# Moving the last u2 addition to GpSimd and reordering the ScalarE, VectorE and TensorE schedules of the adaLN/FFN kernel

A Trainium2 kernel in raw Bass, reviewed for correctness before it was run.

## The reference

~~~python
import numpy as np
import jax
import jax.numpy as jnp
def _softmax(x, axis=-1):
    return jax.nn.softmax(x, axis=axis)
def _gelu(x):
    return jax.nn.gelu(x, approximate=True)
def _silu(x):
    return jax.nn.silu(x)
def _sigmoid(x):
    return jax.nn.sigmoid(x)
def _layernorm(x, axis=-1, eps=1e-05):
    m = jnp.mean(x, axis=axis, keepdims=True)
    v = jnp.var(x, axis=axis, keepdims=True)
    return (x - m) / jnp.sqrt(v + eps)
def _scatter_add(tgt, idx, src, axis=0):
    return tgt.at[idx].add(src)
def _segment_sum(src, seg, n):
    return jax.ops.segment_sum(src, seg, n)
kernel_name = 'mk_adaln_ffn_d1_seqx_r8_30df48'
def setup_inputs(seed: int=0):
    np.random.seed(seed)
    _w = jnp.asarray
    def _rec_inputs():
        import jax
        import jax.numpy as jnp
        _rk = jax.random.key(seed)
        x = -7.109e-05 + 0.9999 * jax.random.normal(jax.random.fold_in(_rk, 1), (8, 128, 512), jnp.float32)
        _lenS = 128 - jax.random.randint(jax.random.fold_in(_rk, 7), (8,), 0, max(1, 128 // 4) + 1, jnp.int32)
        _lenS2 = 128 - jax.random.randint(jax.random.fold_in(_rk, 8), (8,), 0, max(1, 128 // 4) + 1, jnp.int32)
        itok_B_0_15 = jax.random.randint(jax.random.fold_in(_rk, 11), (8,), 0, 16, jnp.int32)
        return (x, itok_B_0_15)
    x, itok_B_0_15 = _rec_inputs()
    def _L0_cond_setup():
        import jax, jax.numpy as jnp
        import numpy as np
        SCALING = 16.0 / 16
        key = jax.random.key(seed)
        k1, k2, k3, k4, k5 = jax.random.split(key, 5)
        B, S, D_IN, D_OUT, R, N_ADPT = (8, 256, 512, 512, 16, 16)
        x = jax.random.normal(k1, (B, S, D_IN), dtype=jnp.float32)
        adapter_indices = jax.random.randint(k2, (B,), 0, N_ADPT, dtype=jnp.int32)
        W = jax.random.normal(k3, (D_IN, D_OUT), dtype=jnp.float32) * 0.02
        lora_A = jax.random.normal(k4, (N_ADPT, D_IN, R), dtype=jnp.float32) * 0.02
        lora_B = jax.random.normal(k5, (N_ADPT, R, D_OUT), dtype=jnp.float32) * 0.02
        return {'x': x, 'adapter_indices': adapter_indices, 'W': W, 'lora_A': lora_A, 'lora_B': lora_B}
    _L0_cond_all = _L0_cond_setup()
    _L0_cond_in = {k: v for k, v in _L0_cond_all.items() if k in ('W', 'lora_A', 'lora_B')}
    del _L0_cond_all
    def _L0_ffn_setup():
        import jax, jax.numpy as jnp
        import numpy as np
        BATCH, TOK, DIM, OUT = (4, 256, 512, 512)
        E, R, TOP_K = (8, 16, 2)
        SCALING = 16.0 / R
        key = jax.random.key(seed)
        ks = jax.random.split(key, 6)
        return {'x': jax.random.normal(ks[0], (BATCH, TOK, DIM), dtype=jnp.float32), 'W_base': jax.random.normal(ks[1], (OUT, DIM), dtype=jnp.float32) / np.sqrt(DIM), 'b_base': jax.random.normal(ks[2], (OUT,), dtype=jnp.float32) * 0.01, 'W_gate': jax.random.normal(ks[3], (E, DIM), dtype=jnp.float32) * 0.01, 'A': jax.random.normal(ks[4], (E, R, DIM), dtype=jnp.float32) / np.sqrt(DIM), 'B': jax.random.normal(ks[5], (OUT, OUT // OUT * R * 0 + R), dtype=jnp.float32)[None].repeat(E, 0) * 0.0 + jax.random.normal(ks[5], (E, OUT, R), dtype=jnp.float32) * 0.02}
    _L0_ffn_all = _L0_ffn_setup()
    _L0_ffn_in = {k: v for k, v in _L0_ffn_all.items() if k in ('W_base', 'b_base', 'W_gate', 'A', 'B')}
    del _L0_ffn_all
    return {'x': x, 'itok_B_0_15': itok_B_0_15, 'L0_cond_W': _L0_cond_in['W'], 'L0_cond_lora_A': _L0_cond_in['lora_A'], 'L0_cond_lora_B': _L0_cond_in['lora_B'], 'L0_ffn_W_base': _L0_ffn_in['W_base'], 'L0_ffn_b_base': _L0_ffn_in['b_base'], 'L0_ffn_W_gate': _L0_ffn_in['W_gate'], 'L0_ffn_A': _L0_ffn_in['A'], 'L0_ffn_B': _L0_ffn_in['B']}
def reference(x, itok_B_0_15, L0_cond_W, L0_cond_lora_A, L0_cond_lora_B, L0_ffn_W_base, L0_ffn_b_base, L0_ffn_W_gate, L0_ffn_A, L0_ffn_B):
    import jax
    import jax.numpy as jnp
    def _L0_cond_ref(x, adapter_indices, W, lora_A, lora_B):
        import jax, jax.numpy as jnp
        import numpy as np
        SCALING = 16.0 / 16
        base_out = jnp.einsum('bsi,io->bso', x, W)
        A = lora_A[adapter_indices]
        Bm = lora_B[adapter_indices]
        xr = jnp.einsum('bsi,bir->bsr', x, A)
        lora_out = jnp.einsum('bsr,bro->bso', xr, Bm)
        return base_out + lora_out * SCALING
    def _L0_ffn_ref(x, W_base, b_base, W_gate, A, B):
        import jax, jax.numpy as jnp
        import numpy as np
        BATCH, TOK, DIM, OUT = (4, 256, 512, 512)
        E, R, TOP_K = (8, 16, 2)
        SCALING = 16.0 / R
        result = jnp.einsum('bnd,od->bno', x, W_base) + b_base
        logits = jnp.einsum('bnd,ed->bne', x, W_gate)
        probs = jax.nn.softmax(logits.astype(jnp.float32), axis=-1)
        top_p, top_i = jax.lax.top_k(probs, TOP_K)
        top_p = top_p / jnp.sum(top_p, axis=-1, keepdims=True)
        top_p = top_p.astype(x.dtype)
        route_w = jnp.sum(jax.nn.one_hot(top_i, E, dtype=x.dtype) * top_p[..., None], axis=-2)
        h = jnp.einsum('bnd,erd->bner', x, A)
        hw = h * route_w[..., None]
        delta = jnp.einsum('bner,eor->bno', hw, B)
        return result + delta * SCALING
    x = x + _L0_ffn_ref(_L0_cond_ref(x, itok_B_0_15, L0_cond_W, L0_cond_lora_A, L0_cond_lora_B), L0_ffn_W_base, L0_ffn_b_base, L0_ffn_W_gate, L0_ffn_A, L0_ffn_B)
    return x
_drawn_inputs = setup_inputs
def setup_inputs(seed=0):
    import zlib
    import numpy as np
    out = dict(_drawn_inputs(seed))
    spreads = {}
    factors = {'L0_ffn_b_base': 6.242, 'L0_ffn_W_gate': 7.537}
    for name, (base, spread) in spreads.items():
        noise = np.random.default_rng([zlib.crc32(name.encode()), seed]).standard_normal(out[name].shape)
        drawn = base * np.exp(spread * noise) if base else spread * noise
        out[name] = jnp.asarray(drawn.astype(out[name].dtype))
    for name, factor in factors.items():
        out[name] = (out[name] * factor).astype(out[name].dtype)
    return out
~~~

## The kernel before

This version passed the check below.

Parts that the change does not touch are left out, as marked.

~~~python
from contextlib import ExitStack
import concourse.bass as bass
from concourse import mybir
F32 = mybir.dt.float32
F32R = mybir.dt.float32r
U32 = mybir.dt.uint32
ALU = mybir.AluOpType
ACT = mybir.ActivationFunctionType
P = 128
NT = 8
D = 512
KC = D // P
R = 16
NA = 16
E = 8
ER = E * R
GH = E + ER
WIDE = GH + D
HALF = D // 2
LEFT = GH + HALF
OWN = R + LEFT
TOP = 2
PAIRS = NT // 2
SEVEN = (2, 3)
X5, X3, C01, C23, X4 = range(5)
SUM1, SUM6, SUM7 = range(3)
Q = 64
ONES = 3 * R
ROWS = ONES + 2
COLS = Q + ROWS
FIRST = D - P
UNSPLIT = KC - 1
WARM_UPS = 24
X_EARLY = 4
DMA = 16
def adaln_ffn_kernel(nc, x_t, itok, fold_in, lora, ffn_b, bias, out):
    ctx = ExitStack()
    with ctx:
        def sb(name, shape, dt=F32):
            return ctx.enter_context(nc.sbuf_tensor(name, shape, dt))
        def sem(name):
            return ctx.enter_context(nc.semaphore(name))
# ... lines 43 to 104 left out
        bank = [ctx.enter_context(nc.psum_tensor(f"bank{i}", [P, 512], F32)) for i in range(8)]
# ... lines 106 to 134 left out
        m5_copied, m4_copied, right_a_copied = sem("m5_copied"), sem("m4_copied"), sem("right_a_copied")
        e_done, z_done, u1_done, u2_done = sem("e_done"), sem("z_done"), sem("u1_done"), sem("u2_done")
        last_right_done = sem("last_right_done")
        cl_summed, cl_plus_i, cl_hi_done, cl_lo_done = sem("cl_summed"), sem("cl_plus_i"), sem("cl_hi_done"), sem("cl_lo_done")
# ... lines 139 to 144 left out
        left_done, xa_hi_done, xa_done, t1_done, xa_t_done = (
            sem("left_done"), sem("xa_hi_done"), sem("xa_done"), sem("t1_done"), sem("xa_t_done"))
        lg_done, lz_done, gate_step, diff_done, exp_done, hw_done = (
            sem("lg_done"), sem("lz_done"), sem("gate_step"), sem("diff_done"), sem("exp_done"), sem("hw_done"))
        t2_done, hw_hi_done, hw_lo_done = sem("t2_done"), sem("hw_hi_done"), sem("hw_lo_done")
        zl_done, zr_done, yl_done, yr_done, out_stored = (
# ... lines 151 to 169 left out
        def left(t):
            return left_bank[t % 4]
        def right(t):
            return right_bank[t % 2][:, 0:HALF]
        def quarters(x, q):
            return x[:, 2 * q:2 * q + 2].rearrange("p t (h c) n -> p (t h) (c n)", h=2)
        def xd(x, q):
            return quarters(x, SEVEN.index(q))[:, 0:3]
        def xd_chunk(x, q, which, c):
            return xd(x, q)[:, which, c * P:(c + 1) * P]
        def xd_free(q):
            return 2 * SEVEN.index(q) + 1
        def mix(q):
            return part(x_flat, 2 * q * D, 3, HALF)
        def la_slot(q):
# ... lines 185 to 189 left out
        GATE = slice(R, R + E)
        H = slice(R + E, R + GH)
        OUT_LEFT = slice(R + GH, OWN)
        LORA_LEFT = slice(R, OWN)
        A_RIGHT = slice(R, R + HALF)
        A_GH = slice(R + HALF, OWN)
        A_GATE = slice(R + HALF, R + HALF + E)
        A_H = slice(R + HALF + E, OWN)
        GH_COLS = slice(R, R + GH)
# ... lines 199 to 263 left out
        def gpsimd_program(pool):
            _, adapters = nc.values_load_multi_w_load_instructions(
                itok[0:1, :], engines=[mybir.EngineType.Pool], min_val=0, max_val=NA - 1)
            for b in range(NT):
                pool.dma_start(lora_raw[:, b, :], lora[bass.ds(adapters[b], 1), :, :].rearrange("a p c -> (a p) c")).then_inc(lora_loaded, DMA)
            nc.gpsimd.memset(ident[:], 0.0).then_inc(ident_zero, 1)
            pool.wait_ge(ident_zero, 1)
            nc.gpsimd.affine_select(out=ident[:], in_=ident[:], compare_op=ALU.not_equal, fill=1.0, base=0,
                                    pattern=[[-1, P]], channel_multiplier=1).then_inc(ident_ready, 1)
            nc.gpsimd.iota(expert_id[:], pattern=[[1, E]], base=0, channel_multiplier=0,
                           allow_small_or_imprecise_dtypes=True).then_inc(const_ready, 1)
            nc.gpsimd.memset(xa_rows[:], 0.0).then_inc(const_ready, 1)
            pool.wait_ge(const_ready, 2)
            for h in range(2):
                nc.gpsimd.memset(xa_rows[:, :, h * Q + ONES:h * Q + ROWS], 1.0).then_inc(const_ready, 1)
            pool.wait_ge(const_ready, 4)
            nc.gpsimd.memset(bw_rows[:, 1].bitcast(F32), 0.0).then_inc(odd_zeros, 1)
            pool.wait_ge(odd_zeros, 1)
            pool.wait_ge(even_zeros, 1)
            def split_la(t):
                if t >= 2:
                    pool.wait_ge(left_done, t - 1)
                nc.gpsimd.tensor_copy(cl_hi[:, :, a_cols(t)], raw_la(t)).then_inc(la_hi_done, 1)
                pool.wait_ge(la_hi_done, t + 1)
                nc.gpsimd.tensor_tensor(cl_lo[:, :, a_cols(t)], raw_la(t), cl_hi[:, :, a_cols(t)].bitcast(F32),
                                        ALU.subtract).then_inc(la_lo_done, 1)
                pool.wait_ge(la_lo_done, t + 1)
            def sum_x(q):
                x, k = quarters(x_raw, q), SEVEN.index(q)
                pool.wait_ge(x_loaded[2 * q], DMA)
                pool.wait_ge(x_loaded[2 * q + 1], DMA)
                pool.wait_ge(x_lo_done, 2 * k + 2)
                nc.gpsimd.tensor_tensor(x_mix[k][:, SUM1], x[:, 0], x[:, 3], ALU.add).then_inc(x_mixed[k], 1)
                nc.gpsimd.tensor_tensor(x_mix[k][:, SUM6], x[:, 2], x[:, 0], ALU.subtract).then_inc(x_mixed[k], 1)
                nc.gpsimd.tensor_tensor(x_mix[k][:, SUM7], x[:, 1], x[:, 3], ALU.subtract).then_inc(x_mixed[k], 1)
            def sum_x_inner(q):
                x, k = quarters(x_raw, q), SEVEN.index(q)
                pool.wait_ge(x_mixed[k], 3)
                nc.gpsimd.tensor_tensor(x[:, 1:3], x[:, 1:3], x[:, 0:4:3], ALU.add).then_inc(x_summed[k], 1)
            def split_la_pair(q):
                a, b, k, slot = 2 * q, 2 * q + 1, SEVEN.index(q), la_slot(q)
                flat = lora_raw[:].rearrange("p t n -> p (t n)")
                whole, first = 2 * KC * R, a * 2 * KC * R
                inner = flat[:, first + 2 * R:first + 2 * R + 2 * (whole - 2 * R)].rearrange(
                    "p (w s) -> p w s", w=2)[:, :, 0:2 * R].rearrange("p w (c r) -> p w c r", c=2)
                outer = flat[:, first:first + 2 * (whole + 2 * R)].rearrange(
                    "p (w s) -> p w s", w=2)[:, :, 0:2 * R].rearrange("p w (c r) -> p w c r", c=2)
                pool.wait_ge(left_done, 2 * SEVEN[0] - 1 + q % 2)
                nc.gpsimd.tensor_tensor(la_diff[:], outer, inner, ALU.subtract).then_inc(la_diff_done, 1)
                nc.gpsimd.tensor_copy(c_hi[:, X5:C01 + 1:2, :, slot], inner).then_inc(la_hi_done, 1)
                pool.wait_ge(la_diff_done, k + 1)
                nc.gpsimd.tensor_copy(c_hi[:, X3:X4 + 1:3, :, slot], la_diff[:]).then_inc(la_hi_done, 1)
                pool.wait_ge(la_hi_done, a + 1)
                nc.gpsimd.tensor_tensor(c_lo[:, X5:C01 + 1:2, :, slot], inner, c_hi[:, X5:C01 + 1:2, :, slot].bitcast(F32),
                                        ALU.subtract).then_inc(la_lo_done, 1)
                pool.wait_ge(la_hi_done, b + 1)
                nc.gpsimd.tensor_tensor(c_lo[:, X3:X4 + 1:3, :, slot], la_diff[:], c_hi[:, X3:X4 + 1:3, :, slot].bitcast(F32),
                                        ALU.subtract).then_inc(la_lo_done, 1)
                pool.wait_ge(la_lo_done, b + 1)
            pool.wait_ge(lora_loaded, NT * DMA)
            split_la(0)
            split_la(1)
            sum_x(2)
            sum_x_inner(2)
            split_la(2)
            sum_x(3)
            split_la(3)
            split_la_pair(2)
            sum_x_inner(3)
            split_la_pair(3)
        def scalar_program(act):
            act.dma_start(w_raw[:, 0, FIRST:D + GH], fold_in[0, :, FIRST:D + GH]).then_inc(w_first_loaded, DMA)
            nc.scalar.activation(table_warm[:], nc.const_aps.tensor(0.0, [P, 1], F32), ACT.Exp)
            act.wait_ge(w_first_loaded, DMA)
            for m in range(KC):
                act.wait_ge(wa_loaded[m], DMA)
                nc.scalar.copy(wt_hi[:, m, :], raw_wt(m)).then_inc(w_hi_done, 1)
                act.wait_ge(wb_loaded[m], DMA)
                if m == 0:
                    nc.scalar.copy(wg_hi[:, 0, LEFT:], w_raw[:, 0, D + LEFT:]).then_inc(w_hi_done, 1)
                else:
                    nc.scalar.copy(wg_hi[:, m, :], raw_wg(m)).then_inc(w_hi_done, 1)
            nc.scalar.copy(wg_hi[:, 0, 0:GH], raw_gh(0)).then_inc(gh0_hi_done, 1)
            def split_x(t):
                act.wait_ge(x_loaded[t], DMA)
                nc.scalar.copy(x_hi[:, t], x_raw[:, t]).then_inc(x_hi_done, 1)
            split_x(0)
            split_x(1)
            act.wait_ge(bias_loaded, DMA)
            nc.scalar.copy(bias_hi[:], bias_raw[:]).then_inc(bias_hi_done, 1)
            act.wait_ge(lora_loaded, NT * DMA)
            for h in range(2):
                nc.scalar.copy(lb(lb_hi, h), raw_lb(h)).then_inc(lb_hi_done, 1)
            act.wait_ge(ffn_b_loaded, DMA)
# ... lines 358 to 385 left out
            def split_x_inner(q):
                act.wait_ge(x_summed[SEVEN.index(q)], 1)
                nc.scalar.copy(quarters(x_hi, q)[:, 1:3], quarters(x_raw, q)[:, 1:3]).then_inc(x_hi_done, 1)
            def split_xd(q):
                act.wait_ge(x_mixed[SEVEN.index(q)], 3)
                act.wait_ge(lg_done, xd_free(q))
                nc.scalar.copy(xd(x_hi, q), x_mix[SEVEN.index(q)]).then_inc(xd_hi_done, 1)
            def split_cs(which, n):
                act.wait_ge(cs_summed, n)
                nc.scalar.copy(cs_hi[:, which], cs_raw[which]).then_inc(cs_hi_done, 1)
            act.wait_ge(x3_summed, 1)
            nc.scalar.copy(c_hi[:, X3, :, A_RIGHT], x3_raw).then_inc(x3_hi_done, 1)
# ... lines 398 to 404 left out
            def copy_xa_t(q):
# ... lines 406 to 408 left out
                nc.scalar.copy(xa_t[0:COLS, q % 2, :], t1_bank[0:COLS, 0:P]).then_inc(xa_t_done, 1)
            def exp_top(t):
                act.wait_ge(diff_done, t + 1)
                nc.scalar.activation(top_exp[:, t % 2], top_diff[:, t % 2], ACT.Exp,
                                     accum_out=top_sum[:, t % 2]).then_inc(exp_done, 1)
            def split_hw(t):
# ... lines 415 to 417 left out
                nc.scalar.copy(hw_hi[:, t % 2, :], t2_bank[:, 0:P]).then_inc(hw_hi_done, 1)
            def copy_left(t):
                act.wait_ge(zl_done, t + 1)
                nc.scalar.copy(y_out[:, t, y_of_left_bank(t)], left(t)[:, in_left_bank(t)]).then_inc(yl_done, 1)
            def copy_right(t):
                act.wait_ge(zr_done, t + 1)
                nc.scalar.copy(y_out[:, t, y_of_right_bank(t)], right(t)).then_inc(yr_done, 1)
            def copy_m5(q):
                act.wait_ge(m5_done, SEVEN.index(q) + 1)
                act.wait_ge(x_lo_done, 2 * q + 2)
                nc.scalar.copy(mix(q)[:, 1], left(2 * q)[:, A_RIGHT]).then_inc(m5_copied, 1)
            def copy_m4(q):
                act.wait_ge(m4_done, SEVEN.index(q) + 1)
                nc.scalar.copy(mix(q)[:, 0], left(2 * q + 1)[:, OUT_LEFT]).then_inc(m4_copied, 1)
            def copy_right_a(q):
                act.wait_ge(xa_done, 2 * q + 1)
                nc.scalar.copy(mix(q)[:, 2], left(2 * q)[:, A_RIGHT]).then_inc(right_a_copied, 1)
            copy_xa_t(0)
            split_x_inner(2)
            exp_top(0)
            exp_top(1)
            act.wait_ge(x4_lo_done, 1)
            nc.scalar.mul(c_lo[:, X3, :, A_GH], c_lo[:, X4, :, GH_COLS].bitcast(F32), -1.0).then_inc(x3_gh_done, 1)
            split_hw(0)
            split_cs(SUM1, 2)
            split_hw(1)
            split_xd(2)
            copy_xa_t(1)
            act.wait_ge(x3_lo_done, 1)
            copy_left(0)
            copy_left(1)
            exp_top(2)
            copy_right(0)
            copy_right(1)
            exp_top(3)
            copy_m5(2)
            copy_m4(2)
            split_hw(2)
            split_cs(SUM7, 4)
            copy_right_a(2)
            split_hw(3)
            act.wait_ge(x_loaded[6], DMA)
            act.wait_ge(x_loaded[7], DMA)
            split_x_outer(3)
            split_x_inner(3)
            copy_xa_t(2)
            split_cs(SUM6, 1)
            copy_left(2)
            exp_top(4)
            copy_right(2)
            copy_left(3)
            copy_right(3)
            exp_top(5)
            copy_m5(3)
            copy_m4(3)
            split_hw(4)
            split_xd(3)
            copy_right_a(3)
            split_hw(5)
            copy_xa_t(3)
            exp_top(6)
            copy_left(4)
            copy_right(4)
            exp_top(7)
            copy_left(5)
            copy_right(5)
            split_hw(6)
            split_hw(7)
            copy_left(6)
            copy_left(7)
            act.wait_ge(yl_done, NT)
            act.dma_start(out[NT - 1, :, 0:HALF], y_out[:, NT - 1, 0:HALF]).then_inc(out_stored, DMA)
        def vector_program(dve):
            nc.vector.memset(bw_rows[:, 0].bitcast(F32), 0.0).then_inc(even_zeros, 1)
            def lo(out, raw, hi, done):
                nc.vector.tensor_tensor(out, raw, hi.bitcast(F32), ALU.subtract).then_inc(done, 1)
            dve.wait_ge(wb_loaded[0], DMA)
            nc.vector.tensor_copy(wg_hi[:, 0, GH:LEFT], w_raw[:, 0, D + GH:D + LEFT]).then_inc(wb_left_hi_done, 1)
            dve.wait_ge(wb_left_hi_done, 1)
            for m in range(KC):
                dve.wait_ge(w_hi_done, 2 * m + 1)
                lo(wt_lo[:, m, :], raw_wt(m), wt_hi[:, m, :], w_lo_done)
                dve.wait_ge(w_hi_done, 2 * m + 2)
                lo(wg_lo[:, m, wg_cols(m)], raw_wg(m), wg_hi[:, m, wg_cols(m)], w_lo_done)
            dve.wait_ge(gh0_hi_done, 1)
            lo(wg_lo[:, 0, 0:GH], raw_gh(0), wg_hi[:, 0, 0:GH], gh0_lo_done)
            def split_x(t):
                dve.wait_ge(x_hi_done, t + 1)
                lo(x_lo[:, t], x_raw[:, t], x_hi[:, t], x_lo_done)
            split_x(0)
            split_x(1)
# ... lines 509 to 519 left out
            for i in range(2):
                dve.wait_ge(cl_summed, i + 1)
                diag = bank[i][:, GH + i * P:GH + (i + 1) * P]
                nc.vector.tensor_tensor(diag, diag, ident[:], ALU.add).then_inc(cl_plus_i, 1)
            for i in range(KC):
                split_left(i)
            dve.wait_ge(cr_summed, 2)
            for n in range(2):
                diag = bank[5][:, n * (HALF + P):n * (HALF + P) + P]
                add = nc.vector.tensor_tensor(diag, diag, ident[:], ALU.add)
            add.then_inc(cr_plus_i, 1)
            dve.wait_ge(cr_hi_done, 1)
            lo(cr_lo[:].rearrange("p c n -> p (c n)"), bank[4][:], cr_hi[:].rearrange("p c n -> p (c n)"), cr_lo_done)
# ... lines 533 to 537 left out
            dve.wait_ge(b22_raw_done, 1)
            nc.vector.tensor_tensor(x3_raw, b12, raw_b22, ALU.subtract).then_inc(x3_summed, 1)
            dve.wait_ge(c01_raw_done, 2)
            nc.vector.tensor_tensor(cs_raw[SUM6], b12, b11, ALU.add).then_inc(cs_summed, 1)
            dve.wait_ge(bw_hi_done, 1)
            lo(bw_lo[:, HALF:], bwl_bank[:, 0:LEFT], bw_hi[:, HALF:], bw_lo_done)
            dve.wait_ge(bw_hi_done, 2)
            lo(bw_lo[:, 0:HALF], bwr_bank[:, 0:HALF], bw_hi[:, 0:HALF], bw_lo_done)
            nc.vector.tensor_tensor(cs_raw[SUM1], b22, b11, ALU.add).then_inc(cs_summed, 1)
            split_x(3)
            for n in (1, 0):
                nc.vector.tensor_tensor(x4_raw[:, n], bank[2 + n][:, 0:LEFT], raw_c01[:, n], ALU.subtract).then_inc(x4_summed, 1)
                nc.vector.tensor_tensor(cs_raw[SUM7][:, n], bank[2 + n][:, GH:LEFT], raw_b22[:, n], ALU.add).then_inc(cs_summed, 1)
            def split_x_outer(q):
                dve.wait_ge(x_hi_done, 2 * q + 1)
# ... lines 553 to 556 left out
            def split_xd(q):
                dve.wait_ge(xd_hi_done, SEVEN.index(q) + 1)
                lo(xd(x_lo, q), x_mix[SEVEN.index(q)], xd(x_hi, q), xd_lo_done)
            def split_cs(which, n):
                dve.wait_ge(cs_hi_done, n)
                lo(cs_lo[:, which], cs_raw[which], cs_hi[:, which], cs_lo_done)
            def sum_z(q):
                k = SEVEN.index(q)
                dve.wait_ge(right_a_copied, k + 1)
                nc.vector.tensor_tensor(mix(q)[:, 2], mix(q)[:, 2], left(2 * q + 1)[:, OUT_LEFT], ALU.subtract).then_inc(z_done, 1)
            def sum_e(q):
                k = SEVEN.index(q)
                dve.wait_ge(m5_copied, k + 1)
                dve.wait_ge(m4_copied, k + 1)
                nc.vector.tensor_tensor(mix(q)[:, 0], mix(q)[:, 0], mix(q)[:, 1], ALU.subtract).then_inc(e_done, 1)
            def seed_u(q):
                k = SEVEN.index(q)
                dve.wait_ge(e_done, k + 1)
                dve.wait_ge(m1_done, k + 1)
                dve.wait_ge(yr_done, 2 * q - 1)
                nc.vector.tensor_tensor(right(2 * q), first_bank[:, M1_COLS], mix(q)[:, 0], ALU.add).then_inc(u1_done, 1)
                dve.wait_ge(u1_done, k + 1)
                dve.wait_ge(z_done, k + 1)
                dve.wait_ge(yr_done, 2 * q)
                nc.vector.tensor_tensor(right(2 * q + 1), right(2 * q), mix(q)[:, 2], ALU.add).then_inc(u2_done, 1)
            def sum_u1(q):
                k = SEVEN.index(q)
                dve.wait_ge(e_done, k + 1)
                dve.wait_ge(m1_done, k + 1)
                nc.vector.tensor_tensor(mix(q)[:, 0], first_bank[:, M1_COLS], mix(q)[:, 0], ALU.add).then_inc(u1_done, 1)
            def sum_u2(q):
                k = SEVEN.index(q)
                dve.wait_ge(u1_done, k + 1)
                dve.wait_ge(z_done, k + 1)
                nc.vector.tensor_tensor(mix(q)[:, 2], mix(q)[:, 2], mix(q)[:, 0], ALU.add).then_inc(u2_done, 1)
            steps = [0]
            def step(instruction):
                instruction.then_inc(gate_step, 1)
                steps[0] += 1
                dve.wait_ge(gate_step, steps[0])
            def split_xa(t):
                q = t // 2
                dve.wait_ge(left_done, t + 1)
                if q >= 2:
                    dve.wait_ge(t1_done, q - 1)
                cols = la_slot(q) if q in SEVEN else a_cols(t)
                xa = left(t)[:, cols].unsqueeze(1).broadcast_to([P, 2, R])
                at = t % 2 * Q
                rows = xa_rows[:, q % 2, at:at + ONES].rearrange("p (n r) -> p n r", n=3)
                nc.vector.tensor_copy(rows[:, 0:2, :].bitcast(F32R), xa).then_inc(xa_hi_done, 1)
                dve.wait_ge(xa_hi_done, t + 1)
                nc.vector.tensor_tensor(rows[:, 2, :].bitcast(F32R), xa[:, 0, :], rows[:, 0, :], ALU.subtract).then_inc(xa_done, 1)
            def split_hw(t):
                dve.wait_ge(hw_hi_done, t + 1)
                if t >= 2:
                    dve.wait_ge(zr_done, t - 1)
                lo(hw_lo[:, t % 2, :], t2_bank[:, 0:P], hw_hi[:, t % 2, :], hw_lo_done)
            def gate(t):
# ... lines 615 to 617 left out
                dve.wait_ge(lg_done, t // 2 + 1)
                step(nc.vector.max(top_val[:, n], logits))
                nc.vector.tensor_scalar(top_diff[:, n], top_val[:, n, 0:TOP], top_val[:, n, 0:1], None,
                                        ALU.subtract).then_inc(diff_done, 1)
                step(nc.vector.max_index(top_idx[:, n], top_val[:, n], logits))
                step(nc.vector.tensor_tensor(onehot[:, n], expert_id[:].unsqueeze(1).broadcast_to([P, TOP, E]),
                                             top_idx[:, n, 0:TOP].unsqueeze(2).broadcast_to([P, TOP, E]), ALU.is_equal))
                dve.wait_ge(exp_done, t + 1)
                nc.vector.reciprocal(top_rcp[:, n], top_sum[:, n])
                step(nc.vector.tensor_tensor(weighted[:, n], onehot[:, n],
                                             top_exp[:, n].unsqueeze(2).broadcast_to([P, TOP, E]), ALU.mult))
                step(nc.vector.tensor_tensor(route[:, n], weighted[:, n, 0, :], weighted[:, n, 1, :], ALU.add))
                if t >= 2:
                    dve.wait_ge(t2_done, t - 1)
                nc.vector.scalar_tensor_tensor(out=hw[:, n].rearrange("p (e r) -> p e r", e=E), in0=h,
                                               scalar=top_rcp[:, n], in1=route[:, n].unsqueeze(2).broadcast_to([P, E, R]),
                                               op0=ALU.mult, op1=ALU.mult).then_inc(hw_done, 1)
            dve.wait_ge(const_ready, 4)
            split_xa(0)
            split_xa(1)
            dve.wait_ge(x3_hi_done, 1)
            lo(c_lo[:, X3, :, A_RIGHT], x3_raw, c_hi[:, X3, :, A_RIGHT], x3_lo_done)
            dve.wait_ge(x4_hi_done, 1)
            lo(c_lo[:, X4, :, LORA_LEFT], x4_raw, c_hi[:, X4, :, LORA_LEFT], x4_lo_done)
            split_x_outer(2)
            gate(0)
            gate(1)
            split_x_inner(2)
            split_xa(2)
            split_hw(0)
            split_xa(3)
            split_hw(1)
            split_cs(SUM1, 1)
            gate(2)
            gate(3)
            sum_e(2)
            split_xa(4)
            split_hw(2)
            split_xa(5)
            split_hw(3)
            sum_z(2)
            split_x_outer(3)
            split_x_inner(3)
            split_xd(2)
            gate(4)
            gate(5)
            split_hw(4)
            seed_u(2)
            split_cs(SUM7, 2)
            sum_e(3)
            split_xa(6)
            split_cs(SUM6, 3)
            split_xa(7)
            split_hw(5)
            sum_z(3)
            split_xd(3)
            gate(6)
            gate(7)
            split_hw(6)
            sum_u1(3)
            split_hw(7)
            sum_u2(3)
            dve.wait_ge(zr_done, NT - 1)
            nc.vector.tensor_tensor(y_out[:, NT - 2, 0:HALF], right(NT - 2), mix(3)[:, 0], ALU.add).then_inc(last_right_done, 1)
            dve.wait_ge(u2_done, len(SEVEN))
            dve.wait_ge(zr_done, NT)
            nc.vector.tensor_tensor(y_out[:, NT - 1, HALF:], right(NT - 1), mix(3)[:, 2], ALU.add).then_inc(last_right_done, 1)
        def tensor_program(pe):
            def product(out, a_hi, a_lo, b_hi, b_lo, first, last):
                nc.tensor.matmul(out, a_hi, b_hi, start=first, stop=False, skip_group_check=True)
                nc.tensor.matmul(out, a_hi, b_lo, start=False, stop=False, skip_group_check=True)
                return nc.tensor.matmul(out, a_lo, b_hi, start=False, stop=last, skip_group_check=True)
            def fold_pass(m, w, wg):
                cols = slice(GH, LEFT) if m == 0 else slice(0, LEFT)
                for i in range(UNSPLIT if m == 0 else KC):
                    rows = slice(i * P, (i + 1) * P)
                    nc.tensor.matmul(bank[i][:, cols], w[:, m, rows], wg[:, m, cols],
                                     start=False, stop=False, skip_group_check=True)
                    nc.tensor.matmul(fold_right(i), w[:, m, rows], wg[:, m, LEFT:],
                                     start=False, stop=False, skip_group_check=True)
            def Left(t, chunks):
                pe.wait_ge(x_lo_done, t + 1)
                pe.wait_ge(la_lo_done, t + 1)
                if t < 2:
                    pe.wait_ge(c01_raw_done, t + 1)
                if t == 2:
                    pe.wait_ge(cs_summed, 4)
                if t >= 4:
                    pe.wait_ge(yl_done, t - 3)
                for c in chunks:
                    if t == 0:
                        pe.wait_ge(cl_lo_done, c + 1)
                    mm = product(left(t)[:, own_cols(t)], x_hi[:, t, c, :], x_lo[:, t, c, :],
                                 cl_hi[:, c, own_cols(t)], cl_lo[:, c, own_cols(t)], c == 0, False)
                if chunks[-1] == KC - 1:
                    mm.then_inc(left_done, 1)
            def Right(t, chunks):
                if t >= 2 and chunks[0] == 0:
                    pe.wait_ge(yr_done, t - 1)
                if t < 2:
                    pe.wait_ge(cs_summed, t + 1)
                if t == 1:
                    pe.wait_ge(b22_raw_done, 1)
                for c in chunks:
                    if t == 0:
                        pe.wait_ge(cr_lo_done, c // 2 + 1)
                    b_hi = cr_hi[:, c, :] if c < 2 else c_hi[:, X5, c - 2, A_RIGHT]
                    b_lo = cr_lo[:, c, :] if c < 2 else c_lo[:, X5, c - 2, A_RIGHT]
                    product(right(t), x_hi[:, t, c, :], x_lo[:, t, c, :], b_hi, b_lo, c == 0, False)
            def seven_left(t, c0, which, q, first):
                own = la_own(q)
                for c in range(2):
                    mm = product(left(t)[:, own], x_hi[:, t if which in (X5, X3) else 2 * q + 1, c0 + c, :],
                                 x_lo[:, t if which in (X5, X3) else 2 * q + 1, c0 + c, :],
                                 c_hi[:, which, c, own], c_lo[:, which, c, own], first and c == 0, False)
                return mm
            def M5(q):
                pe.wait_ge(x_lo_done, 2 * q + 2)
                pe.wait_ge(la_lo_done, 2 * q + 2)
                pe.wait_ge(yl_done, 2 * q - 3)
                if q == SEVEN[0]:
                    pe.wait_ge(cr_lo_done, 2)
                    pe.wait_ge(x5_hi_gh_moved, DMA)
                    pe.wait_ge(x5_lo_gh_moved, DMA)
                seven_left(2 * q, 2, X5, q, True).then_inc(m5_done, 1)
            def M4(q):
                pe.wait_ge(yl_done, 2 * q - 2)
                if q == SEVEN[0]:
                    pe.wait_ge(x4_lo_done, 1)
                seven_left(2 * q + 1, 2, X4, q, True).then_inc(m4_done, 1)
            def M3(q):
                if q == SEVEN[0]:
                    pe.wait_ge(x3_lo_done, 1)
                    pe.wait_ge(x3_gh_done, 2)
                pe.wait_ge(m5_copied, SEVEN.index(q) + 1)
                seven_left(2 * q, 0, X3, q, False).then_inc(left_done, 1)
            def M2(q):
                pe.wait_ge(m4_copied, SEVEN.index(q) + 1)
                seven_left(2 * q + 1, 0, C01, q, False).then_inc(left_done, 1)
            def seven_right(out, q, which, done, seeded):
                pe.wait_ge(xd_lo_done, SEVEN.index(q) + 1)
                if q == SEVEN[0]:
                    pe.wait_ge(cs_lo_done, done)
                for c in range(2):
                    mm = product(out, xd_chunk(x_hi, q, which, c), xd_chunk(x_lo, q, which, c),
                                 cs_hi[:, which, c, :], cs_lo[:, which, c, :], c == 0 and not seeded, False)
                return mm
            def M1(q):
                seven_right(first_bank[:, M1_COLS], q, SUM1, 1, False).then_inc(m1_done, 1)
            def M7(q):
                if q == SEVEN[0]:
                    pe.wait_ge(u2_done, 1)
                pe.wait_ge(yr_done, 2 * q - 1)
                seven_right(right(2 * q), q, SUM7, 2, q == SEVEN[0])
            def M6(q):
                pe.wait_ge(yr_done, 2 * q)
                seven_right(right(2 * q + 1), q, SUM6, 3, q == SEVEN[0])
            def T1(q):
                pe.wait_ge(xa_done, 2 * q + 2)
                if q == 0:
                    pe.wait_ge(ident_ready, 1)
                    pe.wait_ge(const_ready, 4)
                    pe.wait_ge(cs_summed, 3)
                if q - 1 in SEVEN:
                    pe.wait_ge(u1_done, SEVEN.index(q - 1) + 1)
                if q >= 1:
                    pe.wait_ge(xa_t_done, q)
                nc.tensor.transpose(t1_bank[0:COLS, 0:P], xa_rows[:, q % 2, 0:COLS], ident[:]).then_inc(t1_done, 1)
            def Lora_left(q):
                pe.wait_ge(xa_t_done, q + 1)
                if q == 0:
                    pe.wait_ge(even_zeros, 1)
                    pe.wait_ge(odd_zeros, 1)
                    pe.wait_ge(bias_rows_loaded, 8 * DMA)
                pe.wait_ge(bw_loaded[q], 6 * DMA)
                if q in SEVEN:
                    pe.wait_ge(right_a_copied, SEVEN.index(q) + 1)
                    pe.wait_ge(z_done, SEVEN.index(q) + 1)
                for t in (2 * q, 2 * q + 1):
                    cols = slice(0, LEFT) if seven_a(t) else slice(HALF, WIDE)
                    mm = nc.tensor.matmul(left(t)[:, LORA_LEFT], xa_t[0:COLS, q % 2, :], bw_rows[0:COLS, t % 2, q, cols],
                                          start=False, stop=False, skip_group_check=True)
                mm.then_inc(lg_done, 1)
            def Lora_right(q, tiles):
                for t in tiles:
                    cols = slice(HALF + GH, WIDE) if seven_a(t) else slice(0, HALF)
                    mm = nc.tensor.matmul(right(t), xa_t[0:COLS, q % 2, :], bw_rows[0:COLS, t % 2, q, cols],
                                          start=False, stop=False, skip_group_check=True)
                mm.then_inc(lz_done, 1)
            def T2(t):
                pe.wait_ge(hw_done, t + 1)
                if t == 0:
                    pe.wait_ge(bw_lo_done, 2)
# ... lines 811 to 813 left out
            def Delta(t):
# ... lines 815 to 821 left out
                def in_right():
                    cols = y_of_right_bank(t)
                    product(right(t), hw_hi[:, t % 2, :], hw_lo[:, t % 2, :],
                            ffn_b_hi[:, cols], ffn_b_lo[:, cols], False, True).then_inc(zr_done, 1)
                if t == NT - 1:
# ... lines 827 to 876 left out
            for m in range(KC):
                b_hi, b_lo = lb_hi[:, m].rearrange("p h q r -> p (h q r)"), lb_lo[:, m].rearrange("p h q r -> p (h q r)")
                product(bwl_bank[:, 0:LEFT], b_hi, b_lo, wg_hi[:, m, 0:LEFT], wg_lo[:, m, 0:LEFT], m == 0, m == KC - 1)
                mm = product(bwr_bank[:, 0:HALF], b_hi, b_lo, wg_hi[:, m, LEFT:], wg_lo[:, m, LEFT:], m == 0, m == KC - 1)
            mm.then_inc(bw_summed, 1)
            ALL = (0, 1, 2, 3)
            Left(0, ALL)
            Left(1, ALL)
            Right(0, ALL)
            T1(0)
            Right(1, ALL)
            Lora_left(0)
            Lora_right(0, (0, 1))
            Left(2, ALL)
            T2(0)
            Left(3, ALL)
            T2(1)
            Delta(0)
            T1(1)
            Delta(1)
            Lora_left(1)
            M5(2)
            M4(2)
            M3(2)
            T2(2)
            M2(2)
            Right(2, ALL)
            T2(3)
            T1(2)
            Right(3, ALL)
            Lora_left(2)
            Lora_right(1, (2, 3))
            Delta(2)
            Delta(3)
            M5(3)
            M4(3)
            M1(2)
            T2(4)
            M3(3)
            M2(3)
            M7(2)
            T2(5)
            T1(3)
            M6(2)
            Lora_left(3)
            Lora_right(2, (4, 5))
            Delta(4)
            M1(3)
            Delta(5)
            M7(3)
            T2(6)
            M6(3)
            Lora_right(3, (6, 7))
            T2(7)
            Delta(6)
            Delta(7)
        sync_program(nc.sync)
        scalar_program(nc.scalar)
        tensor_program(nc.tensor)
        vector_program(nc.vector)
        gpsimd_program(nc.gpsimd)
def kernel(x, itok_B_0_15, L0_cond_W, L0_cond_lora_A, L0_cond_lora_B, L0_ffn_W_base, L0_ffn_b_base,
           L0_ffn_W_gate, L0_ffn_A, L0_ffn_B):
    import numpy as np
    import concourse.bacc as bacc
    from concourse.bass_utils import run_bass_kernel_spmd
    a = np.asarray
    def chunked(w):
        return a(w).reshape(KC, P, -1)
    fold_in = np.concatenate([chunked(a(L0_cond_W).T), chunked(a(L0_ffn_W_gate).T),
                              chunked(a(L0_ffn_A).reshape(ER, D).T), chunked(a(L0_ffn_W_base).T)], axis=2)
    lora_a = a(L0_cond_lora_A).reshape(NA, KC, P, R).transpose(0, 2, 1, 3).reshape(NA, P, KC * R)
    lora_b = a(L0_cond_lora_B).transpose(0, 2, 1).reshape(NA, KC, P, R).transpose(0, 2, 1, 3).reshape(NA, P, KC * R)
    arrays = {
        "x_t": a(x).reshape(NT, P, KC, P).transpose(0, 3, 2, 1),
        "itok": a(itok_B_0_15).reshape(1, NT),
        "fold_in": fold_in,
        "lora": np.concatenate([lora_a, lora_b], axis=2),
        "ffn_b": a(L0_ffn_B).transpose(0, 2, 1).reshape(ER, D),
# ... lines 956 to 959 left out
    args = [nc.dram_tensor(name, v.shape, mybir.dt.from_np(v.dtype), kind="ExternalInput").ap()
            for name, v in arrays.items()]
    out = nc.dram_tensor("out", (NT, P, D), F32, kind="ExternalOutput").ap()
# ... lines 963 to 966 left out
~~~

## The change

The change shortens the tail of the kernel. The second combination sum of the last seven-product pair moves from VectorE to the idle GpSimd engine, behind waits on `z_done`, `hw_done` and `u1_done`. The `T2` transposes, `split_cs` splits and several ScalarE copies are issued earlier, so that gating results are ready sooner. `M6(3)` and `Lora_right(3)` are split per chunk and per tile, so that `T2(7)` and `Delta(6)` fill the time between them.

~~~diff
--- before.py
+++ after.py
@@ -319,8 +319,14 @@
                 pool.wait_ge(la_hi_done, b + 1)
                 nc.gpsimd.tensor_tensor(c_lo[:, X3:X4 + 1:3, :, slot], la_diff[:], c_hi[:, X3:X4 + 1:3, :, slot].bitcast(F32),
                                         ALU.subtract).then_inc(la_lo_done, 1)
                 pool.wait_ge(la_lo_done, b + 1)
+            def sum_u2(q):
+                k = SEVEN.index(q)
+                pool.wait_ge(z_done, k + 1)
+                pool.wait_ge(hw_done, 2 * q + 2)
+                pool.wait_ge(u1_done, k + 1)
+                nc.gpsimd.tensor_tensor(mix(q)[:, 2], mix(q)[:, 2], mix(q)[:, 0], ALU.add).then_inc(u2_done, 1)
             pool.wait_ge(lora_loaded, NT * DMA)
             split_la(0)
             split_la(1)
             sum_x(2)
@@ -330,8 +336,9 @@
             split_la(3)
             split_la_pair(2)
             sum_x_inner(3)
             split_la_pair(3)
+            sum_u2(3)
         def scalar_program(act):
             act.dma_start(w_raw[:, 0, FIRST:D + GH], fold_in[0, :, FIRST:D + GH]).then_inc(w_first_loaded, DMA)
             nc.scalar.activation(table_warm[:], nc.const_aps.tensor(0.0, [P, 1], F32), ACT.Exp)
             act.wait_ge(w_first_loaded, DMA)
@@ -448,23 +455,23 @@
             copy_left(1)
             exp_top(2)
             copy_right(0)
             copy_right(1)
+            copy_m5(2)
             exp_top(3)
-            copy_m5(2)
             copy_m4(2)
             split_hw(2)
             split_cs(SUM7, 4)
+            split_cs(SUM6, 1)
             copy_right_a(2)
             split_hw(3)
             act.wait_ge(x_loaded[6], DMA)
             act.wait_ge(x_loaded[7], DMA)
             split_x_outer(3)
             split_x_inner(3)
             copy_xa_t(2)
-            split_cs(SUM6, 1)
+            exp_top(4)
             copy_left(2)
-            exp_top(4)
             copy_right(2)
             copy_left(3)
             copy_right(3)
             exp_top(5)
@@ -478,11 +485,11 @@
             exp_top(6)
             copy_left(4)
             copy_right(4)
             exp_top(7)
-            copy_left(5)
             copy_right(5)
             split_hw(6)
+            copy_left(5)
             split_hw(7)
             copy_left(6)
             copy_left(7)
             act.wait_ge(yl_done, NT)
@@ -583,13 +590,8 @@
                 k = SEVEN.index(q)
                 dve.wait_ge(e_done, k + 1)
                 dve.wait_ge(m1_done, k + 1)
                 nc.vector.tensor_tensor(mix(q)[:, 0], first_bank[:, M1_COLS], mix(q)[:, 0], ALU.add).then_inc(u1_done, 1)
-            def sum_u2(q):
-                k = SEVEN.index(q)
-                dve.wait_ge(u1_done, k + 1)
-                dve.wait_ge(z_done, k + 1)
-                nc.vector.tensor_tensor(mix(q)[:, 2], mix(q)[:, 2], mix(q)[:, 0], ALU.add).then_inc(u2_done, 1)
             steps = [0]
             def step(instruction):
                 instruction.then_inc(gate_step, 1)
                 steps[0] += 1
@@ -650,8 +652,9 @@
             split_cs(SUM1, 1)
             gate(2)
             gate(3)
             sum_e(2)
+            split_cs(SUM7, 2)
             split_xa(4)
             split_hw(2)
             split_xa(5)
             split_hw(3)
@@ -660,14 +663,13 @@
             split_x_inner(3)
             split_xd(2)
             gate(4)
             gate(5)
+            split_cs(SUM6, 3)
             split_hw(4)
             seed_u(2)
-            split_cs(SUM7, 2)
             sum_e(3)
             split_xa(6)
-            split_cs(SUM6, 3)
             split_xa(7)
             split_hw(5)
             sum_z(3)
             split_xd(3)
@@ -675,9 +677,8 @@
             gate(7)
             split_hw(6)
             sum_u1(3)
             split_hw(7)
-            sum_u2(3)
             dve.wait_ge(zr_done, NT - 1)
             nc.vector.tensor_tensor(y_out[:, NT - 2, 0:HALF], right(NT - 2), mix(3)[:, 0], ALU.add).then_inc(last_right_done, 1)
             dve.wait_ge(u2_done, len(SEVEN))
             dve.wait_ge(zr_done, NT)
@@ -753,13 +754,13 @@
                 seven_left(2 * q, 0, X3, q, False).then_inc(left_done, 1)
             def M2(q):
                 pe.wait_ge(m4_copied, SEVEN.index(q) + 1)
                 seven_left(2 * q + 1, 0, C01, q, False).then_inc(left_done, 1)
-            def seven_right(out, q, which, done, seeded):
+            def seven_right(out, q, which, done, seeded, chunks=(0, 1)):
                 pe.wait_ge(xd_lo_done, SEVEN.index(q) + 1)
                 if q == SEVEN[0]:
                     pe.wait_ge(cs_lo_done, done)
-                for c in range(2):
+                for c in chunks:
                     mm = product(out, xd_chunk(x_hi, q, which, c), xd_chunk(x_lo, q, which, c),
                                  cs_hi[:, which, c, :], cs_lo[:, which, c, :], c == 0 and not seeded, False)
                 return mm
             def M1(q):
@@ -768,11 +769,11 @@
                 if q == SEVEN[0]:
                     pe.wait_ge(u2_done, 1)
                 pe.wait_ge(yr_done, 2 * q - 1)
                 seven_right(right(2 * q), q, SUM7, 2, q == SEVEN[0])
-            def M6(q):
+            def M6(q, chunks):
                 pe.wait_ge(yr_done, 2 * q)
-                seven_right(right(2 * q + 1), q, SUM6, 3, q == SEVEN[0])
+                seven_right(right(2 * q + 1), q, SUM6, 3, q == SEVEN[0], chunks)
             def T1(q):
                 pe.wait_ge(xa_done, 2 * q + 2)
                 if q == 0:
                     pe.wait_ge(ident_ready, 1)
@@ -896,40 +897,42 @@
             Delta(1)
             Lora_left(1)
             M5(2)
             M4(2)
+            T2(2)
             M3(2)
-            T2(2)
             M2(2)
+            T2(3)
             Right(2, ALL)
-            T2(3)
             T1(2)
             Right(3, ALL)
             Lora_left(2)
             Lora_right(1, (2, 3))
             Delta(2)
             Delta(3)
             M5(3)
             M4(3)
+            T2(4)
             M1(2)
-            T2(4)
             M3(3)
             M2(3)
+            T2(5)
             M7(2)
-            T2(5)
             T1(3)
-            M6(2)
+            M6(2, (0, 1))
             Lora_left(3)
             Lora_right(2, (4, 5))
             Delta(4)
             M1(3)
             Delta(5)
+            T2(6)
             M7(3)
-            T2(6)
-            M6(3)
-            Lora_right(3, (6, 7))
+            M6(3, (0,))
+            Lora_right(3, (6,))
             T2(7)
             Delta(6)
+            M6(3, (1,))
+            Lora_right(3, (7,))
             Delta(7)
         sync_program(nc.sync)
         scalar_program(nc.scalar)
         tensor_program(nc.tensor)
~~~

## The check

The check is the build for the chip, then a run in the instruction-level simulator with its race detector on. The run must end, and the outputs must be finite and agree with the reference within bounds. The ways it can end:

A. it passes
B. a data race: two accesses to the same memory (SBUF, PSUM or DRAM) that nothing orders, a PSUM bank conflict among them
C. a semaphore race: a wait that different increments can meet, or an increment or clear that is not ordered with a wait and can change what the wait sees
D. deadlock or hang: instructions wait on each other for ever, whether the build finds the cycle, the simulator stops, or the run times out
E. NaN or inf turns up in an output or on the way
F. wrong values: finite, but they differ from the reference by more than the check allows
G. a read of memory that was never written or still holds another tile's data, or an access out of bounds
H. the build refuses the kernel: no space, an operand or instruction that the hardware rules do not allow, or a check of the builder such as low-precision accumulation
I. the chip stops the program with an error

## The review, before the run

**Deadlock.** Each moved wait was followed across the engines.
- `split_cs(SUM7, 2)` on VectorE now precedes `split_xa(4)`. It needs ScalarE's `split_hw(2)`, hence `T2(2)`, which needs `hw_done` 3 and earlier splits. All of these come first.
- `T2(3)` needs `hw_lo_done` 3 (by the evident pattern of the omitted lines). That sits behind `split_xa(4)`, which needs `left_done` 5 from `M3(2)`, issued earlier on TensorE.
- `T2(5)` needs `split_hw(4)`, then `T2(4)`, now ahead of `M1(2)`. `M7(2)` needs `seed_u(2)`, which needs `M1(2)`, already issued.
- `exp_top(4)` needs `Lora_left(2)`, which needs `copy_xa_t(2)`, still ahead of it.
- `M6(3, (0,))` needs `yr_done` 6 from `copy_right(5)`, which sits behind `exp_top(7)` and gate 7. Gate 7 needs only `t2_done` 6.

No cycle was found.

**Counts.**
- `cs_hi_done` and `cs_lo_done` keep the order SUM1, SUM7, SUM6, matching waits 1, 2 and 3.
- `lz_done` gains a fifth increment, but only at the end, past any slot-reuse wait.
- `u2_done` now has two incrementers. TensorE's wait for 1 in `M7(2)` precedes `M1(3)`. That product feeds `sum_u1(3)`, then GpSimd, so the second increment cannot meet the first wait. The final wait for 2 needs both.

**PSUM.**
- `M6(3)` starts its group only at c == 0. Chunk 1 accumulates in the same `right(7)` bank.
- The work between the two chunks goes to `right(6)`, the `left` banks and `t2_bank`. Nothing clears the bits of `right(7)`.
- VectorE reads `right(6)` while TensorE finishes `right(7)`, which is a different bank.
- `T1` waits on `u1_done`, which fits `first_bank` sharing a bank with `t1_bank`. The earlier `T2` calls then do not disturb it.

**GpSimd operands.** `mix(3)[:, 2]` is ordered by `z_done` 2 and `mix(3)[:, 0]` by `u1_done` 2. Both are in SBUF. VectorE's last addition waits on `u2_done` 2. This side is closed.

**Least trusted: the VectorE tail.** The old order was `sum_u1(3)`, `split_hw(7)`, `sum_u2(3)`, then the addition for tile 6. The removed `sum_u2` contained `dve.wait_ge(u1_done, k + 1)`. That wait also covered the next reader of `mix(3)[:, 0]`:

`nc.vector.tensor_tensor(y_out[:, NT - 2, 0:HALF], right(NT - 2), mix(3)[:, 0], ALU.add)`

Now only `dve.wait_ge(zr_done, NT - 1)` and the waits inside `split_hw(7)` stand between the write in `sum_u1(3)` and this read.
- `zr_done` 7 comes from `Delta(6)`, which depends on `hw_lo_done` 7. That is `split_hw(6)`, issued before `sum_u1(3)`.
- `split_hw(7)` waits on `hw_hi_done` 8, which goes back to `T2(7)`, `hw_done` 8 and `hw_lo_done` 7. Of these, the VectorE completions `hw_done` 8 and `hw_lo_done` 7 precede `sum_u1(3)`.
- `T1(3)` waits only for `u1_done` 1.
- GpSimd waits for `u1_done` 2, but its result returns through `u2_done`, which VectorE waits on after the tile 6 addition.
- `hw_lo_done` 8, the first later VectorE completion, gates `Delta(7)`, hence `zr_done` 8 and not 7.

No semaphore path therefore leads from the write to the read. Only the issue order of VectorE does.

The Trainium skill's VectorE page says the drain between operations does not make a same-engine read-after-write safe without a semaphore. It also measured one intervening operation as enough on silicon, and `split_hw(7)` is one. A detector that works on semaphore order gives no credit for that.

The kernel fences such pairs everywhere else. Examples are `step`, `xa_hi_done`, `e_done`, and the old wait on `u2_done` across one intervening operation. The values would probably come out right; the ordering is what is missing. A `dve.wait_ge(u1_done, 2)` before the tile 6 addition would close it.

**Numerics.** The terms are the same and finite. Only the interleaving changes.

Chances: A 19%, B 70%, C 4%, D 3%, E 0.5%, F 2%, G 0.5%, H 0.5%, I 0.5%.

Forecast: B

## The result

The version failed with a data race.

~~~text
RaceCondition: Single-core race (core 0)
READ(x_raw) without proper synchronization with prior op WRITE(x_raw) which is DVE instruction #143, but this READ is only synchronized with DVE instructions through #142.
Prior Instruction I-1137 : DVE TensorTensor wait:S[m1_done]>=2 out=[dt.float32@x_raw_set+3072:[[4096, 128], [1, 256]]] in=[dt.float32@bank3_set+256:[[512, 128], [1, 256]], dt.float32@x_raw_set+3072:[[4096, 128], [1, 256]]] op=AluOpType.add  update:S[u1_done]++1
Current Instruction I-1142 : DVE TensorTensor wait:S[zr_done]>=7 out=[dt.float32@w_raw_set+3072:[[4640, 128], [1, 256]]] in=[dt.float32@bank4_set:[[512, 128], [1, 256]], dt.float32@x_raw_set+3072:[[4096, 128], [1, 256]]] op=AluOpType.add  update:S[last_right_done]++1
~~~

## The repair

A later version passed the same check. Against the failing version:

~~~diff
--- before.py
+++ after.py
@@ -672,18 +672,19 @@
             split_xa(7)
             split_hw(5)
             sum_z(3)
             split_xd(3)
             gate(6)
             gate(7)
             split_hw(6)
             sum_u1(3)
             split_hw(7)
+            dve.wait_ge(u1_done, len(SEVEN))
             dve.wait_ge(zr_done, NT - 1)
             nc.vector.tensor_tensor(y_out[:, NT - 2, 0:HALF], right(NT - 2), mix(3)[:, 0], ALU.add).then_inc(last_right_done, 1)
             dve.wait_ge(u2_done, len(SEVEN))
             dve.wait_ge(zr_done, NT)
             nc.vector.tensor_tensor(y_out[:, NT - 1, HALF:], right(NT - 1), mix(3)[:, 2], ALU.add).then_inc(last_right_done, 1)
         def tensor_program(pe):
             def product(out, a_hi, a_lo, b_hi, b_lo, first, last):
                 nc.tensor.matmul(out, a_hi, b_hi, start=first, stop=False, skip_group_check=True)
                 nc.tensor.matmul(out, a_hi, b_lo, start=False, stop=False, skip_group_check=True)
~~~

## Why

**The pair.** The prior instruction waits on `S[m1_done]>=2`, adds `bank3_set+256` to `x_raw_set+3072`, writes the sum back there and updates `u1_done`. `mix(q)` is `part(x_flat, 2 * q * D, 3, HALF)`, so `mix(3)[:, 0]` starts at 2·3·512 = 3072 with 256 elements. `sum_u1(3)` waits for `m1_done` at k + 1 = 2. The prior instruction is therefore `sum_u1(3)`.

The current instruction waits on `S[zr_done]>=7`, reads `x_raw_set+3072` and updates `last_right_done`. NT - 1 is 7, so it is the tile 6 addition, `y_out[:, NT - 2, 0:HALF] = right(NT - 2) + mix(3)[:, 0]`.

**Why nothing orders them.** Both run on VectorE, and the checker does not take issue order as completion. Before the change, `sum_u2(3)` stood between them with `dve.wait_ge(u1_done, k + 1)`. With k = 1 that is `u1_done` at 2, the completion of `sum_u1(3)`. The wait was written for `sum_u2`, but every later VectorE instruction stood behind it, the tile 6 addition included.

The change moved `sum_u2` to GpSimd and the wait went with it. GpSimd still waits with `pool.wait_ge(u1_done, k + 1)`, so its own read is ordered. Its result returns to VectorE through `u2_done`, and VectorE waits on that only after the tile 6 addition.

What remains ahead of that addition is `hw_hi_done` inside `split_hw(7)`, another `zr_done` wait there (6), and `zr_done` 7. `zr_done` 7 is raised by `Delta(6)`, which multiplies with `hw_lo` of tile 6. That comes from `split_hw(6)`, the VectorE instruction written just before `sum_u1(3)`. The message says the write is #143 and that the read is synchronised only through #142. That is one instruction short, and it fits #142 being the subtraction in `split_hw(6)`. The body of `Delta` is partly left out, so this identification is an inference.

**The repair.** The single added line is `dve.wait_ge(u1_done, len(SEVEN))`, before the wait on `zr_done`. `u1_done` is raised once by `seed_u(2)` and once by `sum_u1(3)`, so 2 means that the write is complete. This is a true ordering of producer and consumer, not a way of quieting the checker. It cannot stall for ever on account of the addition, because the producer is earlier on the same engine.

**What did not have to be undone.** The repaired version keeps the rest of the change: `sum_u2` on GpSimd with its three waits, the earlier `T2` calls, the moved `split_cs` and copies, and the split of `M6(3)` and `Lora_right(3)`. It passes the check with all of them in place, so none of them had to be undone; the move of `sum_u2` mattered here because its wait left VectorE with it.

**Not settled.** No run shows which value the unfenced addition would have read. Putting the wait elsewhere, for example directly after `sum_u1(3)`, was not run.

## On a chip

Probably no harm with this spacing, but nothing shown ran it on a chip. The Trainium skill's VectorE page says the drain does not make a same-engine read-after-write safe and reports stale reads between consecutive operations, but also that one intervening VectorE operation removed them; `split_hw(7)` is such an operation here. That is a measurement of other operand patterns, so the safety would rest on the schedule and not on a semaphore.

## The review in hindsight

The review named the fault and chose the right letter. The deciding step was to ask what else the removed wait had protected: "That wait also covered the next reader of `mix(3)[:, 0]`". It then followed `zr_done` 7 and `hw_hi_done` 8 back to their sources and found that `zr_done` 7 reaches only as far as `split_hw(6)`. The message's "only synchronized with DVE instructions through #142", one before the write, agrees with that. The wait it proposed, `dve.wait_ge(u1_done, 2)`, is the repair.

One small slip lies in the deadlock part: "Gate 7 needs only `t2_done` 6". `gate` also has `dve.wait_ge(lg_done, t // 2 + 1)`, which is 4 for tile 7. `Lora_left(3)` raises it and is issued before `M6(3, (0,))`, so the conclusion stands.

## What to carry to other kernels

When an operation moves to another engine, its waits leave the old engine with it, so list every later instruction there that relied on them, not only the moved operation's own operands. For each such reader, follow the remaining waits back and check that one of them reaches the completion of the write. Two instructions on one VectorE queue still need a semaphore wait or an explicit drain for a read after a write, even with another operation between them, if the race detector is to accept them.
